# Staging of the routing rows through DRAM, their split reload into RS, and the waits of the filter matmuls

A Trainium2 kernel in raw Bass, reviewed for correctness before it was run.

## The reference

~~~python
import numpy as np
import jax
import jax.numpy as jnp
def _softmax(x, axis=-1):
    return jax.nn.softmax(x, axis=axis)
def _gelu(x):
    return jax.nn.gelu(x, approximate=True)
def _silu(x):
    return jax.nn.silu(x)
def _sigmoid(x):
    return jax.nn.sigmoid(x)
def _layernorm(x, axis=-1, eps=1e-05):
    m = jnp.mean(x, axis=axis, keepdims=True)
    v = jnp.var(x, axis=axis, keepdims=True)
    return (x - m) / jnp.sqrt(v + eps)
def _scatter_add(tgt, idx, src, axis=0):
    return tgt.at[idx].add(src)
def _segment_sum(src, seg, n):
    return jax.ops.segment_sum(src, seg, n)
kernel_name = 'mk_metaformer_d1_conv_nchw512_r4_1ee51f'
def setup_inputs(seed: int=0):
    np.random.seed(seed)
    _w = jnp.asarray
    def _rec_inputs():
        import jax
        import jax.numpy as jnp
        _gk = jax.random.key(seed)
        x = -0.000125 + 0.9999 * jax.random.normal(jax.random.fold_in(_gk, 1), (16, 128, 16, 16), jnp.float32)
        return x
    x = _rec_inputs()
    def _L0_conv_setup():
        import jax, jax.numpy as jnp
        import numpy as np
        from jax import lax
        DIM = 128
        MED = 2 * DIM
        NF = 4
        SIZE = 16
        FS = SIZE // 2 + 1
        HR = int(0.5 * DIM)
        HS = int(0.5 * DIM)
        B = 16
        def _conv1x1(x, w, b):
            return jnp.einsum('bchw,oc->bohw', x, w[:, :, 0, 0]) + b[None, :, None, None]
        def _conv3x3(x, w, b):
            return lax.conv_general_dilated(x, w, (1, 1), 'SAME') + b[None, :, None, None]
        key = jax.random.key(seed)
        ks = jax.random.split(key, 12)
        n = lambda k, shape, s=0.02: jax.random.normal(k, shape, jnp.float32) * s
        return dict(x=jax.random.normal(ks[0], (B, DIM, SIZE, SIZE), jnp.float32), w_pw1=n(ks[1], (MED, DIM)), w_pw2=n(ks[2], (DIM, MED)), star_scale=jnp.ones((1,), jnp.float32), star_bias=jnp.zeros((1,), jnp.float32), rw_fc1_w=n(ks[3], (HR, DIM, 1, 1)), rw_fc1_b=jnp.zeros((HR,), jnp.float32), rw_conv_w=n(ks[4], (HR, HR, 1, 1)), rw_conv_b=jnp.zeros((HR,), jnp.float32), rw_fc2_w=n(ks[5], (NF * MED, HR, 1, 1)), rw_fc2_b=jnp.zeros((NF * MED,), jnp.float32), sp_fc1_w=n(ks[6], (HS, DIM, 3, 3)), sp_fc1_b=jnp.zeros((HS,), jnp.float32), sp_fc2_w=n(ks[7], (NF * MED, HS, 3, 3)), sp_fc2_b=jnp.zeros((NF * MED,), jnp.float32), complex_weights=n(ks[8], (SIZE, FS, NF, 2), 0.02), spatial_weights=n(ks[9], (SIZE, SIZE, NF), 0.03))
    _L0_conv_all = _L0_conv_setup()
    _L0_conv_in = {k: v for k, v in _L0_conv_all.items() if k in ('w_pw1', 'w_pw2', 'star_scale', 'star_bias', 'rw_fc1_w', 'rw_fc1_b', 'rw_conv_w', 'rw_conv_b', 'rw_fc2_w', 'rw_fc2_b', 'sp_fc1_w', 'sp_fc1_b', 'sp_fc2_w', 'sp_fc2_b', 'complex_weights', 'spatial_weights')}
    del _L0_conv_all
    def _L0_ffn_setup():
        import jax, jax.numpy as jnp
        import numpy as np
        NUM_EXPERTS = 8
        TOP_K = 2
        key = jax.random.key(seed)
        ks = jax.random.split(key, 5)
        B, T, D, H, E = (8, 1024, 128, 384, NUM_EXPERTS)
        scale = 0.02
        x = jax.random.normal(ks[0], (B, T, D), dtype=jnp.float32)
        gate_w = jax.random.normal(ks[1], (E, D), dtype=jnp.float32) * scale
        w1 = jax.random.normal(ks[2], (E, H, D), dtype=jnp.float32) * scale
        w3 = jax.random.normal(ks[3], (E, H, D), dtype=jnp.float32) * scale
        w2 = jax.random.normal(ks[4], (E, D, H), dtype=jnp.float32) * scale
        return {'x': x, 'gate_w': gate_w, 'w1': w1, 'w3': w3, 'w2': w2}
    _L0_ffn_all = _L0_ffn_setup()
    _L0_ffn_in = {k: v for k, v in _L0_ffn_all.items() if k in ('gate_w', 'w1', 'w3', 'w2')}
    del _L0_ffn_all
    return {'x': x, 'L0_conv_w_pw1': _L0_conv_in['w_pw1'], 'L0_conv_w_pw2': _L0_conv_in['w_pw2'], 'L0_conv_star_scale': _L0_conv_in['star_scale'], 'L0_conv_star_bias': _L0_conv_in['star_bias'], 'L0_conv_rw_fc1_w': _L0_conv_in['rw_fc1_w'], 'L0_conv_rw_fc1_b': _L0_conv_in['rw_fc1_b'], 'L0_conv_rw_conv_w': _L0_conv_in['rw_conv_w'], 'L0_conv_rw_conv_b': _L0_conv_in['rw_conv_b'], 'L0_conv_rw_fc2_w': _L0_conv_in['rw_fc2_w'], 'L0_conv_rw_fc2_b': _L0_conv_in['rw_fc2_b'], 'L0_conv_sp_fc1_w': _L0_conv_in['sp_fc1_w'], 'L0_conv_sp_fc1_b': _L0_conv_in['sp_fc1_b'], 'L0_conv_sp_fc2_w': _L0_conv_in['sp_fc2_w'], 'L0_conv_sp_fc2_b': _L0_conv_in['sp_fc2_b'], 'L0_conv_complex_weights': _L0_conv_in['complex_weights'], 'L0_conv_spatial_weights': _L0_conv_in['spatial_weights'], 'L0_ffn_gate_w': _L0_ffn_in['gate_w'], 'L0_ffn_w1': _L0_ffn_in['w1'], 'L0_ffn_w3': _L0_ffn_in['w3'], 'L0_ffn_w2': _L0_ffn_in['w2']}
def reference(x, L0_conv_w_pw1, L0_conv_w_pw2, L0_conv_star_scale, L0_conv_star_bias, L0_conv_rw_fc1_w, L0_conv_rw_fc1_b, L0_conv_rw_conv_w, L0_conv_rw_conv_b, L0_conv_rw_fc2_w, L0_conv_rw_fc2_b, L0_conv_sp_fc1_w, L0_conv_sp_fc1_b, L0_conv_sp_fc2_w, L0_conv_sp_fc2_b, L0_conv_complex_weights, L0_conv_spatial_weights, L0_ffn_gate_w, L0_ffn_w1, L0_ffn_w3, L0_ffn_w2):
    import jax
    import jax.numpy as jnp
    def _L0_conv_ref(x, w_pw1, w_pw2, star_scale, star_bias, rw_fc1_w, rw_fc1_b, rw_conv_w, rw_conv_b, rw_fc2_w, rw_fc2_b, sp_fc1_w, sp_fc1_b, sp_fc2_w, sp_fc2_b, complex_weights, spatial_weights):
        import jax, jax.numpy as jnp
        import numpy as np
        from jax import lax
        DIM = 128
        MED = 2 * DIM
        NF = 4
        SIZE = 16
        FS = SIZE // 2 + 1
        HR = int(0.5 * DIM)
        HS = int(0.5 * DIM)
        B = 16
        def _conv1x1(x, w, b):
            return jnp.einsum('bchw,oc->bohw', x, w[:, :, 0, 0]) + b[None, :, None, None]
        def _conv3x3(x, w, b):
            return lax.conv_general_dilated(x, w, (1, 1), 'SAME') + b[None, :, None, None]
        Bn, _, H, W = x.shape
        r = jax.nn.relu(_conv1x1(x, rw_fc1_w, rw_fc1_b))
        r = jax.nn.relu(_conv1x1(r, rw_conv_w, rw_conv_b))
        r = _conv1x1(r, rw_fc2_w, rw_fc2_b)
        routeing = jax.nn.softmax(r.mean(axis=(2, 3)).reshape(Bn, NF, MED), axis=1)
        s = jax.nn.relu(_conv3x3(x, sp_fc1_w, sp_fc1_b))
        s = _conv3x3(s, sp_fc2_w, sp_fc2_b)
        spatial_routeing = jax.nn.softmax(s.mean(axis=(2, 3)).reshape(Bn, NF, MED), axis=1)
        xc = jnp.transpose(x, (0, 2, 3, 1))
        xp = jnp.einsum('bhwc,mc->bhwm', xc, w_pw1)
        xp = star_scale * jnp.square(jax.nn.relu(xp)) + star_bias
        xf = jnp.fft.rfft2(xp, axes=(1, 2), norm='ortho')
        cw = lax.complex(complex_weights[..., 0], complex_weights[..., 1])
        weight = jnp.einsum('bfc,hwf->bhwc', routeing.astype(cw.dtype), cw)
        spatial_weight = jnp.einsum('bfc,hwf->bhwc', spatial_routeing, spatial_weights)
        xs = jnp.fft.irfft2(xf * weight, s=(H, W), axes=(1, 2), norm='ortho')
        out = xp * spatial_weight + xs
        out = jnp.einsum('bhwm,dm->bhwd', out, w_pw2)
        return jnp.transpose(out, (0, 3, 1, 2))
    def _L0_ffn_ref(x, gate_w, w1, w3, w2):
        import jax, jax.numpy as jnp
        import numpy as np
        NUM_EXPERTS = 8
        TOP_K = 2
        B, T, D = x.shape
        E = gate_w.shape[0]
        xf = x.reshape(-1, D)
        N = xf.shape[0]
        gate_logits = xf @ gate_w.T
        weights, indices = jax.lax.top_k(gate_logits, TOP_K)
        weights = jax.nn.softmax(weights, axis=-1)
        combine = jnp.zeros((N, E), dtype=xf.dtype).at[jnp.arange(N)[:, None], indices].add(weights)
        out = jnp.zeros_like(xf)
        for e in range(E):
            h = jax.nn.silu(xf @ w1[e].T) * (xf @ w3[e].T)
            y = h @ w2[e].T
            out = out + combine[:, e:e + 1] * y
        return out.reshape(B, T, D)
    def _gn(v, G=32, eps=1e-05):
        B_, C_, H_, W_ = v.shape
        g = v.reshape(B_, G, C_ // G, H_, W_)
        m = jnp.mean(g, axis=(2, 3, 4), keepdims=True)
        s = jnp.var(g, axis=(2, 3, 4), keepdims=True)
        return ((g - m) / jnp.sqrt(s + eps)).reshape(v.shape)
    def _ln_c(v, eps=1e-06):
        m = jnp.mean(v, axis=1, keepdims=True)
        s = jnp.var(v, axis=1, keepdims=True)
        return (v - m) / jnp.sqrt(s + eps)
    def _ln_t(v, eps=1e-05):
        m = jnp.mean(v, axis=-1, keepdims=True)
        s = jnp.var(v, axis=-1, keepdims=True)
        return (v - m) / jnp.sqrt(s + eps)
    def _to_tokens(v):
        B_, C_, H_, W_ = v.shape
        return v.reshape(B_, C_, H_ * W_).transpose(0, 2, 1)
    def _from_tokens(t, like):
        B_, C_, H_, W_ = like.shape
        return t.transpose(0, 2, 1).reshape(B_, C_, H_, W_)
    x = x + _L0_conv_ref(_ln_c(x), L0_conv_w_pw1, L0_conv_w_pw2, L0_conv_star_scale, L0_conv_star_bias, L0_conv_rw_fc1_w, L0_conv_rw_fc1_b, L0_conv_rw_conv_w, L0_conv_rw_conv_b, L0_conv_rw_fc2_w, L0_conv_rw_fc2_b, L0_conv_sp_fc1_w, L0_conv_sp_fc1_b, L0_conv_sp_fc2_w, L0_conv_sp_fc2_b, L0_conv_complex_weights, L0_conv_spatial_weights)
    t = _to_tokens(x)
    t = t + _L0_ffn_ref(_ln_t(t), L0_ffn_gate_w, L0_ffn_w1, L0_ffn_w3, L0_ffn_w2)
    x = _from_tokens(t, x)
    return x
_drawn_inputs = setup_inputs
def setup_inputs(seed=0):
    import zlib
    import numpy as np
    out = dict(_drawn_inputs(seed))
    spreads = {'L0_conv_rw_fc1_b': (0.0, 0.8),
     'L0_conv_rw_conv_b': (0.0, 0.8),
     'L0_conv_rw_fc2_b': (0.0, 0.8),
     'L0_conv_sp_fc1_b': (0.0, 0.8),
     'L0_conv_sp_fc2_b': (0.0, 0.8)}
    factors = {'L0_conv_w_pw1': 8.0,
     'L0_conv_w_pw2': 8.0,
     'L0_conv_rw_fc1_w': 8.0,
     'L0_conv_rw_conv_w': 8.0,
     'L0_conv_rw_fc2_w': 8.0,
     'L0_conv_sp_fc1_w': 8.0,
     'L0_conv_sp_fc2_w': 8.0,
     'L0_conv_complex_weights': 8.0,
     'L0_conv_spatial_weights': 8.0,
     'L0_ffn_gate_w': 8.0,
     'L0_ffn_w1': 7.902,
     'L0_ffn_w3': 7.841,
     'L0_ffn_w2': 7.846}
    for name, (base, spread) in spreads.items():
        noise = np.random.default_rng([zlib.crc32(name.encode()), seed]).standard_normal(out[name].shape)
        drawn = base * np.exp(spread * noise) if base else spread * noise
        out[name] = jnp.asarray(drawn.astype(out[name].dtype))
    for name, factor in factors.items():
        out[name] = (out[name] * factor).astype(out[name].dtype)
    return out
~~~

## The kernel before

This version passed the check below.

Parts that the change does not touch are left out, as marked.

~~~python
from contextlib import ExitStack
import numpy as np
import concourse.bass as bass
from concourse import mybir
ALU = mybir.AluOpType
ACT = mybir.ActivationFunctionType
AX = mybir.AxisListType
F32 = mybir.dt.float32
F32R = mybir.dt.float32r
I32 = mybir.dt.int32
U32 = mybir.dt.uint32
F16 = mybir.dt.float16
ds = bass.ds
P = 128
DIM = 128
MED = 2 * DIM
NF = 4
SIZE = 16
FS = SIZE // 2 + 1
PIX = SIZE * SIZE
BATCH = 16
PAIRS = BATCH // 2
HALF = 64
TAPS = 9
PAD = SIZE + 2
NTOK = BATCH * PIX
TILES = NTOK // P
E = 8
HID = 384
HC = HID // P
SLOT_TILES = 2 * TILES + E
RUN_TILES = (2 * NTOK + E * (P - 1)) // P
BUFS = 8
AHEAD = 5
X_CHUNKS = (0, 1, 3, 5, PAIRS)
GROUPS = 4
GCOLS = 2 * TILES // GROUPS
EARLY = 4 * (PAIRS - 3)
LN_C_EPS = 1e-6
LN_T_EPS = 1e-5
def fourier_tables():
    h = np.arange(8)[:, None]
    w = np.arange(16)[None, :]
    forward = np.zeros((2, P, P), np.float64)
    inverse = np.zeros((2, P, P), np.float64)
    sel = np.zeros((2, 2, SIZE * FS, 2, P), np.float64)
    def at(ky, kx):
        return (ky % SIZE) * FS + kx
    for par in range(2):
        kys = range(par, SIZE, 2)
        full = [(ky, kx) for ky in kys for kx in range(1, 8)]
        full += [(ky, kx) for ky in kys if 0 < ky < 8 for kx in (0, 8)]
        real = [(ky, kx) for ky in kys if ky in (0, 8) for kx in (0, 8)]
        assert 2 * len(full) + len(real) == P
        for n, (ky, kx) in enumerate(full):
            th = (2 * np.pi / SIZE) * (ky * h + kx * w)
            re, im = n, n + 64
            forward[par, :, re] = np.cos(th).ravel()
            forward[par, :, im] = -np.sin(th).ravel()
            inverse[par, re] = 2 * np.cos(th).ravel() / PIX
            inverse[par, im] = -2 * np.sin(th).ravel() / PIX
# ... lines 62 to 65 left out
            for b, cr, ci in terms:
# ... lines 67 to 69 left out
                sel[1, 1, b, par, im] += ci
        for n, (ky, kx) in enumerate(real):
            row = (len(full) + n) if n < 2 else (64 + len(full) + n - 2)
            cs = np.cos((2 * np.pi / SIZE) * (ky * h + kx * w)).ravel()
# ... lines 74 to 101 left out
        for k in range(2):
            step(n * 2 + 1 + k, 1 - k)
    step(PAIRS - 1, 1)
def tile_loop(eng, step):
    for b in range(BUFS):
        step(b, b)
    with eng.Fori(1, SLOT_TILES // BUFS - 1) as n:
        for b in range(BUFS):
            step(n * BUFS + b, b)
    for b in range(RUN_TILES - (SLOT_TILES - BUFS)):
        step(SLOT_TILES - BUFS + b, b)
def first(i):
    return isinstance(i, int) and i == 0
def last(i, n):
    return isinstance(i, int) and i == n - 1
def deferred(i):
    return isinstance(i, int) and i >= PAIRS - 2
def flat(ap):
    return ap.rearrange("p a n -> p (a n)")
def metaformer(nc, io):
    with ExitStack() as ctx:
        def sb(name, shape, dt=F32):
            return ctx.enter_context(nc.sbuf_tensor(name, shape, dt))
        tn_dram = nc.dram_tensor("tn_dram", (NTOK, DIM), F32).ap()
        r_dram = nc.dram_tensor("r_dram", (2, 2, NF, PAIRS * 4 * P), F32).ap()
        y_dram = nc.dram_tensor("y_dram", (2 * NTOK + SLOT_TILES * P, DIM), F32).ap()
        ident = sb("ident", [P, P])
        fwd = sb("fwd", [P, 2, P])
        inv = sb("inv", [P, 2, PIX])
        sp1 = sb("sp1", [P, TAPS, HALF])
        rw1 = sb("rw1", [P, HALF])
        rwc = sb("rwc", [P, P])
        route1_b = sb("route1_b", [P, 3])
        route_b = sb("route_b", [P, 2 * NF * 2])
        wp1 = sb("wp1", [P, MED])
        wp2 = sb("wp2", [P, 2, DIM])
        star_sb = sb("star_sb", [P, 2])
        star_s, star_b = star_sb[:, 0:1], star_sb[:, 1:2]
        gate = sb("gate", [P, P])
        cw_a = sb("cw_a", [P, NF, 2])
        cw_b = sb("cw_b", [SIZE * FS - P, NF, 2])
        coef = sb("coef", [P, 6, P], F32R)
        coef_hl = sb("coef_hl", [NF, 2, 4 * P + PIX], F32R)
        sw_rows = sb("sw_rows", [NF, PIX])
        mhalf = sb("mhalf", [P, 4])
        var_eps = sb("var_eps", [P, 2, 4])
        table_probe = sb("table_probe", [P, 1])
        tri = sb("tri", [P, P], F16)
        ones = sb("ones", [P, P], F16)
        T = sb("T", [P, TILES, DIM])
# ... lines 152 to 170 left out
        rw_k = sb("rw_k", [P, P])
        lg = sb("lg", [P, 2, NF, 2, BATCH])
        lmax = sb("lmax", [P, 2, 32])
        lsum = sb("lsum", [P, 2, 32])
        r_hl = sb("r_hl", [P, 2, 2, P], F32R)
        RS = sb("RS", [P, 2, 2, PAIRS, P], F32R)
        q_word = sb("q_word", [1, SLOT_TILES // BUFS], I32)
# ... lines 178 to 182 left out
        with nc.sbuf_tensor("shared", [P, 7680], F32) as shared:
            pass
        sb("shared_low", [P, 7680 - E * HID])
        w3_hi = sb("w3_hi", [P, E * HID], F32R)
        rw2 = sb("rw2", [P, NF * MED])
        turned_b = sb("turned_b", [P, NF * MED])
        turned = [t[:].rearrange("p (e n) -> p e n", e=2) for t in (rw2, turned_b)]
        with nc.sbuf_tensor("star", [P, 2, PAIRS, 512], F32) as star, nc.sbuf_tensor("buf", [P, 8, 512], F32) as buf:
# ... lines 191 to 197 left out
        tnt = [buf[:, 4, :], buf[:, 5, :]]
        sp2 = shared[:, 0:5 * NF * MED].rearrange("p (t n) -> p t n", t=5)
        sel, sel_b = spec[:, 0, PAIRS - 2:PAIRS, :], spec[0:SIZE * FS - P, 1, PAIRS - 2:PAIRS, :]
        def area(tensor, first_col):
# ... lines 202 to 235 left out
        id_row, q_low, q_high = half_tables(GCOLS), half_tables(2 * TILES), half_tables(2 * TILES)
        hb = area(shared[:, :].bitcast(F16), 0)
        oh_s = [hb(P * GCOLS).rearrange("p (s n) -> p s n", n=GCOLS) for _ in range(2)]
        oh_j, oh_id = ([hb(SLOT_TILES * GCOLS).rearrange("p (j n) -> p j n", n=GCOLS) for _ in range(2)]
                       for _ in range(2))
        ff = area(shared[:, :], 0)
        xg, yo = ([ff(P) for _ in range(BUFS)] for _ in range(2))
        xgt = [[xgt_hl[:, u, h] for h in range(2)] for u in range(2)]
        silu, hid, hidt = ([ff(HID), ff(HID)] for _ in range(3))
        w1_hl = (RS[:].rearrange("p c g b m -> p (c g b m)")[:, 0:E * HID], w_lo[:, 0:E * HID])
        w3_hl = (w3_hi[:, :], w_lo[:, E * HID:2 * E * HID])
        w_chunks = [(n, c) for n in range(2) for c in range(E * HID // 512)]
        cc = area(star_area, 0)
        ya, yb = ([cc(512) for _ in range(PAIRS)] for _ in range(2))
        bank = [ctx.enter_context(nc.psum_tensor(f"bank{n}", [P, 512], F32)) for n in range(8)]
        ps_tr, ps_r, ps_pw, ps_x, ps_conv = bank[0], bank[1], bank[2:4], bank[4:6], bank[6:8]
        ps_w, ps_v, ps_y = bank[0:3], (bank[3:5], bank[5:7]), bank[7]
        ps_tot, ps_rank, ps_idx = bank[0], bank[1], bank[2]
        ps_lo = bank[3:7]
        p_x, p_y, p_h1, p_h3, p_ht = bank[0], bank[1], bank[2:4], bank[4:6], bank[6:8]
        S = {n: ctx.enter_context(nc.semaphore(n)) for n in (
            "ident_in consts_in tab_in x_in0 x_in1 x_in2 x_in3 route_in w1_in w3_in w2_in w_hi w_lo pad_zero coef_zero mhalf_set coef_ps "
            "coef_hi coef_lo coef_in a_stats a_aggr a_eps a_rstd a_norm a_tr a_xc a_xp a_pw a_conv a_rw1 a_relu_s "
            "a_relu_r a_rw2 a_rsum a_rows a_relu a_sq a_star a_fold a_dft a_spec r_cols r_full r_taps r_mm "
            "r_log r_max r_sub r_exp r_sum r_rec r_norm r_tr r_hi r_lo r_out0 r_out1 r_rows b_w b_sw b_p b_cross b_u b_y "
            "b_vt b_vts b_w2 b_t b_stats b_aggr b_eps b_rstd b_norm b_turned0 b_turned1 b_tn0 b_tn1 b_tr b_tnt "
            "b_gate b_logit q_iota q_zero q_tri q_dve q_ready q_exp_done q_count q_oh_tile q_oh_ready q_oh_used "
            "q_tables g_idx s_idx f_tr f_xh f_xt f_h f_silu f_act f_ht f_hts f_y f_ys "
            "w_neg w_dif rs_zero k_zero w_zero r_cat c_weighed c_sum c_done out_sent").split()}
        S.update({f"{n}{b}": ctx.enter_context(nc.semaphore(f"{n}{b}")) for n in ("g_x", "y_out") for b in range(BUFS)})
        S.update({f"c_in{i}": ctx.enter_context(nc.semaphore(f"c_in{i}")) for i in range(PAIRS)})
        def star_at(j, i):
            return flat(star[:, j, ds(i, 1), :])
        def spec_at(lo, hi, e, i):
            return flat(spec[lo:hi, e, ds(i, 1), :])
        def tokens(i):
            return T[:, ds(i * 4, 4), :]
        CONSTS = 16 * 8
        block = ctx.enter_context(nc.Block())
        @block.sync
        def _(sp):
            x_pairs = io["x"].rearrange("(i p q) c -> p i (q c)", p=P, q=4)
            consts = ((), ((wp1, "wp1"), (sp1, "sp1")), ((fwd, "fwd"),), ())
            for c in range(4):
                for dst, name in consts[c]:
                    sp.dma_start(dst[:], io[name]).then_inc(S["consts_in"], 16)
                i0, i1 = X_CHUNKS[c], X_CHUNKS[c + 1]
                sp.dma_start(T[:, 4 * i0:4 * i1, :].rearrange("p (i q) c -> p i (q c)", q=4), x_pairs[:, i0:i1, :])\
                    .then_inc(S[f"x_in{c}"], 16)
            for dst, name in ((inv, "inv"), (wp2, "wp2"), (route_b, "route_b"),
                              (sw_rows, "sw_rows"), (cw_a, "cw_a"), (cw_b, "cw_b")):
                sp.dma_start(dst[:], io[name]).then_inc(S["tab_in"], 16)
            sp.wait_ge(S["w_zero"], 3)
            sp.dma_start(gate[:, 0:E], io["gate"]).then_inc(S["tab_in"], 16)
            sp.dma_start(sel, io["sel_a"]).then_inc(S["tab_in"], 16)
            sp.dma_start(sel_b, io["sel_b"]).then_inc(S["tab_in"], 16)
            sp.dma_start(sp2[0:HALF, 0:5], io["sp2_even"]).then_inc(S["route_in"], 16)
            sp.dma_start(sp2[HALF:P, 0:4], io["sp2_odd"]).then_inc(S["route_in"], 16)
            for g in range(2):
                sp.dma_start(rw2[HALF * g:HALF * g + HALF], io["rw2"]).then_inc(S["route_in"], 16)
            sp.wait_ge(S["coef_zero"], 1)
            sp.wait_ge(S["coef_hi"], 2)
            sp.wait_ge(S["coef_lo"], 2)
            for r in range(4):
                sp.dma_start(coef[4 * r:4 * r + 4, 0:4, :].bitcast(F32), coef_hl[:, r // 2, 0:4 * P].rearrange(
                    "f (c k) -> f c k", c=4).bitcast(F32)).then_inc(S["coef_in"], 16)
                sp.dma_start(coef[16 + 4 * r:20 + 4 * r, 4:6, :].bitcast(F32), coef_hl[:, r // 2, 4 * P:4 * P + PIX].rearrange(
                    "f (c k) -> f c k", c=2).bitcast(F32)).then_inc(S["coef_in"], 16)
            sp.wait_ge(S["r_hi"], 1)
            sp.wait_ge(S["r_lo"], 1)
            for s in (1, 0):
                sp.dma_start(r_dram[s].rearrange("h f (x m) -> (f x) h m", m=P), r_hl[:, :, s, :].bitcast(F32))\
                    .then_inc(S[f"r_out{s}"], 16)
            sp.wait_ge(S["rs_zero"], 2)
            for s in (1, 0):
                sp.wait_ge(S[f"r_out{s}"], 16)
                for half in range(2):
                    r0 = 16 * (1 - s) + 8 * half
                    sp.dma_start(RS[r0:r0 + 8].rearrange("r c g b m -> r (c g b m)").bitcast(F32),
                                 r_dram[s].rearrange("h f n -> (h f) n")).then_inc(S["r_rows"], 16)
            def turn_spectrum(i, u):
                wait_apart(sp, S["a_spec"], i * 2 + 2)
                wait_done(sp, S["b_cross"], i * 2 - 2)
                for lo, hi in ((0, 64), (64, 0)):
                    sp.dma_start(turned[u][lo:lo + 64], spec[hi:hi + 64, :, ds(i, 1), :].rearrange("p e i n -> p e (i n)"))\
                        .then_inc(S[f"b_turned{u}"], 16)
            def store_tn(i, u):
                sp.wait_ge(S["b_norm"], i + 1)
                sp.dma_start(tn_dram[ds(i * (4 * P), 4 * P), :].rearrange("(p q) d -> p q d", p=P),
                             xn[:, u, :, :]).then_inc(S[f"b_tn{u}"], 16)
            sp.wait_ge(S["r_mm"], 1)
            for i in range(4):
                turn_spectrum(i, i % 2)
            def store_and_turn(i, u):
                store_tn(i, u)
                if i + 4 < PAIRS:
                    turn_spectrum(i + 4, u)
            for i in range(PAIRS - 2):
                store_and_turn(i, i % 2)
            sp.wait_ge(S["b_u"], 2 * PAIRS)
            sp.dma_start(w1s, io["w1"]).then_inc(S["w1_in"], 16)
            sp.dma_start(w3s, io["w3"]).then_inc(S["w3_in"], 16)
            store_tn(PAIRS - 2, 0)
            store_tn(PAIRS - 1, 1)
            sp.wait_ge(S["b_cross"], 2 * PAIRS)
            sp.dma_start(w2s, io["w2"]).then_inc(S["w2_in"], 16)
            for b in range(BUFS):
                sp.wait_ge(S[f"y_out{b}"], 16 * len(range(b, RUN_TILES, BUFS)))
            y_pairs = y_dram[0:2 * NTOK, :].rearrange("(k i p q) d -> k i p (q d)", k=2, p=P, q=4)
            for i in range(PAIRS):
                for k, y in enumerate((ya[i], yb[i])):
                    sp.dma_start(y, y_pairs[k, i])\
                        .then_inc(S[f"c_in{i}"], 16)
        @block.gpsimd
        def _(pool):
# ... lines 351 to 380 left out
            pool.affine_select(out=tri[:, :], in_=tri[:, :], compare_op=ALU.is_ge, fill=0.0, base=0,
                               pattern=[[-1, P]], channel_multiplier=1).then_inc(S["q_tri"], 1)
            rs_flat = RS[:].rearrange("p c g b m -> p (c g b m)").bitcast(F32)
            pool.memset(rs_flat[:, 0:2048], 0.0).then_inc(S["rs_zero"], 1)
            phase_a(1, 1)
# ... lines 386 to 394 left out
            pool.wait_ge(S["r_taps"], 2)
            for ap, pat, base, cm in (
                    (q_rev.rearrange("p (t e) -> p t e", e=E), [[0, TILES], [-1, E]], E, 0),
                    (id_row.rearrange("p (i q) -> p i q", q=4), [[4 * P, GCOLS // 4], [1, 4]], 1, 4),
# ... lines 399 to 402 left out
                    (q_jtok.rearrange("p (e j) -> p e j", e=E), [[0, E], [P, SLOT_TILES]], 0, 0)):
                pool.iota(ap, pat, base=base, channel_multiplier=cm,
                          allow_small_or_imprecise_dtypes=True).then_inc(S["q_iota"], 1)
            pool.memset(q_one, 1.0).then_inc(S["q_iota"], 1)
# ... lines 407 to 409 left out
            def spatial(i, u):
                for j in range(2):
                    pool.wait_ge(S["b_sw"], i * 2 + j + 1)
                    wait_done(pool, S["b_vt"], i * 2 - 2)
                    pool.tensor_tensor(u_c[u][j], star_at(j, i), sw_c[j], ALU.mult).then_inc(S["b_u"], 1)
            def spectral(i, u):
                for e in range(2):
                    pool.wait_ge(S["b_cross"], i * 2 + e + 1)
                    wait_done(pool, S["b_vt"], i * 2 - 2)
                    pool.tensor_tensor(y_c[u][e], prod[e], cross[e], ALU.add).then_inc(S["b_y"], 1)
            def phase_b(i, u):
                if not last(i, PAIRS):
                    spatial(i + 1, 1 - u)
                if not first(i):
                    inv_std("b_aggr", "b_eps", "b_rstd", LN_T_EPS, i - 1, 1 - u)
                if not last(i, PAIRS):
# ... lines 426 to 432 left out
            def gather(j):
                wait_done(pool, S["f_tr"], j - BUFS + 1)
                pool.indirect_dma_start(xg[j % BUFS], None, tn_dram, bass.IndirectOffsetOnAxis(
                    ap=idx_gather[:, j:j + 1], axis=0)).then_inc(S[f"g_x{j % BUFS}"], 16)
            def scatter(j):
                pool.wait_ge(S["f_ys"], j + 1)
                pool.indirect_dma_start(y_dram, bass.IndirectOffsetOnAxis(ap=idx_scatter[:, j:j + 1], axis=0),
                                        yo[j % BUFS], None).then_inc(S[f"y_out{j % BUFS}"], 16)
            pool.wait_ge(S["g_idx"], 1)
# ... lines 442 to 457 left out
        def _(act):
# ... lines 459 to 493 left out
                act.wait_ge(S["a_conv"], i + 1)
                act.activation(s_all[:, ds(i, 1), :, :].rearrange("p o a b -> p (o a b)"), ps_conv[u][:, 0:PIX],
                               ACT.Relu, bias=route1_b[:, 0:1]).then_inc(S["a_relu_s"], 1)
                act.wait_ge(S["a_rw1"], i + 1)
                act.activation(r1[:, :], ps_r[:, 0:PIX], ACT.Relu, bias=route1_b[:, 1:2]).then_inc(S["a_relu_r"], 1)
                if not last(i, PAIRS):
                    image(i + 1, 1 - u)
                act.wait_ge(S["a_rw2"], i + 1)
                act.activation(r2[:, :], ps_r[:, 0:PIX], ACT.Relu, bias=route1_b[:, 2:3],
                               accum_out=rsum[:, ds(i, 1)]).then_inc(S["a_rsum"], 1)
            act.wait_ge(S["pad_zero"], 1)
            image(0, 0)
            act.wait_ge(S["consts_in"], CONSTS)
            pair_loop(act, phase_a)
            act.wait_ge(S["coef_ps"], 1)
            act.activation(coef_hl[:, 0, 0:4 * P], ps_x[0][0:NF, :], ACT.Copy).then_inc(S["coef_hi"], 1)
            act.activation(coef_hl[:, 0, 4 * P:4 * P + PIX], sw_rows[:, :], ACT.Copy).then_inc(S["coef_hi"], 1)
            act.wait_ge(S["r_sub"], 1)
            lg_flat = lg[:].rearrange("p s f c b -> p (s f c b)")
            act.activation(lg_flat, lg_flat, ACT.Exp).then_inc(S["r_exp"], 1)
            star_relu(PAIRS - 1)
            act.wait_ge(S["r_tr"], 1)
            act.activation(r_hl[:, 0, :, :].rearrange("p s m -> p (s m)"), ps_tr[:, 0:2 * P], ACT.Copy)\
                .then_inc(S["r_hi"], 1)
            star_square(PAIRS - 1)
            def spatial(i):
                for j in range(2):
                    act.wait_ge(S["b_w"], i * 6 + j + 1)
                    wait_done(act, S["b_u"], i * 2 + j - 1)
                    act.activation(sw_c[j], ps_w[j][:, :], ACT.Copy).then_inc(S["b_sw"], 1)
            def branch_copy(i, u, m):
                act.wait_ge(S["b_vt"], i * 2 + m + 1)
                wait_done(act, S["b_w2"], i - 1)
                act.activation(vt_c[u][m], ps_v[u][m][:, :], ACT.Copy).then_inc(S["b_vts"], 1)
            def gate_copy(i, u):
                act.wait_ge(S["b_tr"], i + 1)
                wait_done(act, S["b_gate"], i - 1)
                act.activation(tnt[u], ps_v[1 - u][0][:, :], ACT.Copy).then_inc(S["b_tnt"], 1)
            def phase_b(i, u):
                if not last(i, PAIRS):
                    spatial(i + 1)
                branch_copy(i, u, 0)
                if not isinstance(i, int) or 2 <= i < PAIRS - 1:
                    gate_copy(i - 2, u)
                branch_copy(i, u, 1)
            spatial(0)
            filter_loop(act, phase_b)
            def weight_high(n):
                act.wait_ge(S[("w1_in", "w3_in")[n]], 16)
                act.wait_ge(S["b_w"], 6 * PAIRS)
                if n == 1:
                    act.wait_ge(S["b_vt"], 2 * PAIRS)
# ... lines 546 to 571 left out
            def step(j, u):
# ... lines 573 to 576 left out
                act.activation(silu[u], p_h1[u][:, 0:HID], ACT.Silu).then_inc(S["f_silu"], 1)
                if not first(j):
                    hidden_copy(j - 1, 1 - u)
            x_high(0, 0)
            tile_loop(act, lambda j, b: step(j, b % 2))
            hidden_copy(RUN_TILES - 1, (RUN_TILES - 1) % 2)
            def weigh(i):
                act.wait_ge(S[f"c_in{i}"], 32)
                for t in range(4):
                    cols = slice(t * DIM, (t + 1) * DIM)
                    op = act.activation(ya[i][:, cols], ya[i][:, cols], ACT.Copy,
                                        scale=mix[:, 0, 4 * i + t:4 * i + t + 1])
                op.then_inc(S["c_weighed"], 1)
# ... lines 590 to 599 left out
        def _(pe):
# ... lines 601 to 649 left out
            n = 0
            for part in range(2):
                for cw, table in ((cw_a, sel), (cw_b, sel_b)):
                    mm = pe.matmul(ps_x[0][0:NF, :], cw[:, :, part], table[:, part, :], start=(n == 0), stop=(n == 3))
                    n += 1
            mm.then_inc(S["coef_ps"], 1)
            pe.wait_ge(S["route_in"], 64)
            pe.wait_ge(S["w_zero"], 3)
            pe.wait_ge(S["r_cat"], 6)
            pe.wait_ge(S["a_xp"], PAIRS)
            pe.wait_ge(S["a_relu_s"], PAIRS)
            pe.wait_ge(S["a_rsum"], PAIRS)
            for k in range(2 * NF):
                block_k = slice(k % 4 * P, (k % 4 + 1) * P)
                for t in range(5):
                    pe.matmul(ps_conv[k // 4][:, block_k], sp2[:, t, k * P:(k + 1) * P], tap_k[:, t, :],
                              start=(t == 0), stop=(t == 4))
                mm = pe.matmul(bank[k // 4][:, block_k], rw2[:, k * P:(k + 1) * P], rw_k[:, :], start=True, stop=True)
            mm.then_inc(S["r_mm"], 1)
            star_matmul(PAIRS - 1, 1)
            pe.wait_ge(S["coef_lo"], 2)
            forward(PAIRS - 2, 0)
            pe.wait_ge(S["r_norm"], 1)
            for s in range(2):
                mm = pe.transpose(ps_tr[:, s * P:(s + 1) * P], lg[:, s].rearrange("p f c b -> p (f c b)"),
                                  ident[:, :])
            mm.then_inc(S["r_tr"], 1)
            pe.wait_ge(S["coef_in"], 16 * 8)
            pe.wait_ge(S["r_rows"], 16 * 4)
            pe.wait_ge(S["a_relu"], 2 * PAIRS)
            ring = (4, 5, 0, 2, 1, 3)
            def filters(i, order):
                free = ((("b_cross", i * 2 - 1),), (("b_p", i * 2),), (("b_cross", i * 2),),
                        (("b_sw", i * 2 + 1),), (("b_sw", i * 2 + 2),), (("b_p", i * 2 + 1),))
                for n in order:
                    for name, count in free[n]:
                        wait_done(pe, S[name], count)
                    pe.matmul(ps_w[n % 3][:, :], coef[:, ring[n], :],
                              RS[:, :, :, ds(i, 1), :].rearrange("r c g b m -> r g c (b m)"), start=True, stop=True)\
                        .then_inc(S["b_w"], 1)
            def branch(i, u, m):
                pe.wait_ge(S["b_u"], i * 2 + 2)
                if not isinstance(i, int) or i >= 3:
                    if m == 0:
                        pe.wait_ge(S["b_tnt"], i - 2)
                    else:
                        pe.wait_ge(S["b_logit"], i - 2)
                wait_done(pe, S["b_vts"], i * 2 - 3 + m)
                for g in range(2):
                    for j in range(2):
                        pe.matmul(ps_v[u][m][:, (2 * g + j) * P:(2 * g + j + 1) * P],
                                  u_c[u][j][:, g * MED + m * P:g * MED + (m + 1) * P], ident[:, :],
                                  start=(g == 0 and j == 0), stop=False, is_transpose=True)
                pe.wait_ge(S["b_y"], i * 2 + 2)
                for e in range(2):
                    for g in range(2):
                        mm = pe.matmul(ps_v[u][m][:, g * PIX:(g + 1) * PIX],
                                       y_c[u][e][:, g * MED + m * P:g * MED + (m + 1) * P], inv[:, e, :],
                                       start=False, stop=(e == 1 and g == 1))
# ... lines 709 to 729 left out
            def phase_b(i, u):
                lagging = not isinstance(i, int) or 2 <= i < PAIRS - 1
                if not last(i, PAIRS):
                    filters(i + 1, (0, 1, 2))
                if not first(i):
                    project(i - 1, 1 - u)
                if not last(i, PAIRS):
# ... lines 737 to 753 left out
            def weight_rest(k):
                n, c = w_chunks[k]
                cols = slice(c * 512, (c + 1) * 512)
                pe.wait_ge(S["w_hi"], n + 1)
                wait_done(pe, S["w_lo"], k - 3)
                pe.matmul(ps_lo[k % 4][:, :], ident[:, :], (w1s, w3s)[n][:, cols], start=True, stop=False)
                pe.matmul(ps_lo[k % 4][:, :], nident[:, :], (w1_hl, w3_hl)[n][0][:, cols], start=False, stop=True)\
                    .then_inc(S["w_dif"], 1)
            pe.wait_ge(S["w_neg"], 1)
# ... lines 763 to 795 left out
            def step(j, b):
# ... lines 797 to 799 left out
                if b == 0:
                    word = pe.snap(word_reg, min_val=0, max_val=E ** (BUFS + 2) - 1)
                    held[:] = [(word // E ** k) % E for k in range(BUFS + 2)]
                cols = ds(held[b] * HID, HID)
                pe.wait_ge(S["f_xt"], j + 1)
                wait_done(pe, S["f_act"], j - 1)
                for n, (xs, ws) in enumerate(((0, 0), (0, 1), (1, 0))):
                    for psum, w_hl in ((p_h1[u], w1_hl), (p_h3[u], w3_hl)):
                        mm = pe.matmul(psum[:, 0:HID], xgt[u][xs], w_hl[ws][:, cols], start=(n == 0), stop=(n == 2))
                mm.then_inc(S["f_h"], 1)
                if b == 2 and (not isinstance(j, int) or j + BUFS < RUN_TILES):
                    pe.reg_load(word_reg, tile_experts[0:1, ds((j - b) // BUFS + 1, 1)])
                if not first(j):
                    turn(j - 1, 1 - u)
                if not isinstance(j, int) or j >= 2:
# ... lines 815 to 828 left out
        def _(dve):
# ... lines 830 to 852 left out
            def phase_a(i, u):
                if first(i):
                    dve.wait_ge(S["consts_in"], CONSTS)
                if not deferred(i):
# ... lines 857 to 891 left out
            for g in range(2):
                half, cols = slice(HALF * g, HALF * g + HALF), slice(PAIRS * g, PAIRS * g + PAIRS)
                dve.tensor_copy(tap_k[0:HALF, 0:5, cols], taps[half, 0:TAPS:2, :]).then_inc(S["r_cat"], 1)
                dve.tensor_copy(tap_k[HALF:P, 0:4, cols], taps[half, 1:TAPS:2, :]).then_inc(S["r_cat"], 1)
                dve.tensor_copy(rw_k[half, cols], rsum[half, :]).then_inc(S["r_cat"], 1)
            dve.wait_ge(S["coef_hi"], 2)
            dve.tensor_tensor(coef_hl[:, 1, 0:4 * P], ps_x[0][0:NF, :], coef_hl[:, 0, 0:4 * P].bitcast(F32),
                              ALU.subtract).then_inc(S["coef_lo"], 1)
            dve.tensor_tensor(coef_hl[:, 1, 4 * P:4 * P + PIX], sw_rows[:, :],
# ... lines 901 to 903 left out
            for s, banks in ((0, ps_conv), (1, bank[0:2])):
                for h in range(2):
                    dve.scalar_tensor_tensor(
                        out=lg[:, s].rearrange("p f c b -> p (f c) b")[:, 4 * h:4 * h + 4],
                        in0=banks[h][:, :].rearrange("p (k n) -> p k n", k=4)[:, :, 0:BATCH], scalar=1.0 / PIX,
                        in1=route_b[:, 8 * s + 4 * h:8 * s + 4 * h + 4].unsqueeze(2).to_broadcast([P, 4, BATCH]),
                        op0=ALU.mult, op1=ALU.add).then_inc(S["r_log"], 1)
            lg_f = lg[:].rearrange("p s f c b -> p s f (c b)")
            dve.wait_ge(S["r_log"], 4)
            dve.tensor_reduce(lmax[:, :, :], lg_f.rearrange("p s f r -> p s r f"), AX.X, ALU.max)\
                .then_inc(S["r_max"], 1)
            dve.wait_ge(S["r_max"], 1)
            dve.tensor_tensor(lg_f, lg_f, lmax[:, :, :].unsqueeze(2).to_broadcast([P, 2, NF, 32]), ALU.subtract)\
                .then_inc(S["r_sub"], 1)
            dve.wait_ge(S["r_exp"], 1)
            dve.tensor_reduce(lsum[:, :, :], lg_f.rearrange("p s f r -> p s r f"), AX.X, ALU.add)\
                .then_inc(S["r_sum"], 1)
            dve.wait_ge(S["r_sum"], 1)
            dve.reciprocal(lmax[:, :, :], lsum[:, :, :]).then_inc(S["r_rec"], 1)
            dve.wait_ge(S["r_rec"], 1)
            dve.tensor_tensor(lg_f, lg_f, lmax[:, :, :].unsqueeze(2).to_broadcast([P, 2, NF, 32]), ALU.mult)\
                .then_inc(S["r_norm"], 1)
            spectrum_copy(PAIRS - 2)
            dve.wait_ge(S["r_hi"], 1)
            dve.tensor_tensor(r_hl[:, 1, :, :].rearrange("p s m -> p (s m)"), ps_tr[:, 0:2 * P],
                              r_hl[:, 0, :, :].rearrange("p s m -> p (s m)").bitcast(F32), ALU.subtract)\
                .then_inc(S["r_lo"], 1)
            star_scale(PAIRS - 1)
            def filter_products(i, u, e):
                n_p, n_s = (2, 3) if e == 0 else (4, 5)
                dve.wait_ge(S["b_w"], i * 6 + n_p + 1)
                wait_done(dve, S["b_y"], i * 2 + e - 1)
                dve.tensor_tensor(prod[e], spec_at(0, P, e, i), ps_w[n_p % 3][:, :], ALU.mult)\
                    .then_inc(S["b_p"], 1)
                dve.wait_ge(S["b_w"], i * 6 + n_s + 1)
                dve.wait_ge(S[f"b_turned{u}"], (i - u) * 16 + 32)
                dve.tensor_tensor(cross[e], turned[u][:, e, :], ps_w[n_s % 3][:, :], ALU.mult)\
                    .then_inc(S["b_cross"], 1)
            def residual(i, u):
                dve.wait_ge(S["b_w2"], i + 1)
# ... lines 944 to 965 left out
            def top_two(t0, t1):
                n = t1 - t0
                def part(a):
                    return by_tile(a)[:, t0:t1]
                source = logits[:, t0:t1, :]
                for k in range(2):
                    then(dve.tensor_reduce(q_m[k][:, t0:t1], source, AX.X, ALU.max))
                    then(dve.tensor_tensor(part(q_eq), source, over_experts(q_m[k][:, t0:t1], n), ALU.is_equal))
                    then(dve.tensor_tensor(part(q_val), part(q_eq), part(q_rev), ALU.mult))
                    then(dve.tensor_reduce(q_c[:, t0:t1], part(q_val), AX.X, ALU.max))
                    then(dve.tensor_tensor(part(q_oh[k]), part(q_rev), over_experts(q_c[:, t0:t1], n), ALU.is_equal))
                    if k == 0:
                        then(dve.scalar_tensor_tensor(out=part(q_l2), in0=part(q_oh[0]), scalar=-3.0e38, in1=source,
                                                      op0=ALU.mult, op1=ALU.add))
                        source = part(q_l2)
            def phase_b(i, u):
                if not last(i, PAIRS):
                    filter_products(i + 1, 1 - u, 0)
                if not first(i):
                    residual(i - 1, 1 - u)
                if not last(i, PAIRS):
                    filter_products(i + 1, 1 - u, 1)
                else:
                    dve.wait_ge(S["q_iota"], 8 + BUFS)
                    dve.wait_ge(S["b_logit"], PAIRS - 3)
                    top_two(0, EARLY)
                if not first(i):
                    normalise_tokens(i - 1, 1 - u)
                if not isinstance(i, int) or 2 <= i < PAIRS - 1:
# ... lines 995 to 1034 left out
            for g in range(GROUPS):
                u, cols = g % 2, slice(g * GCOLS, (g + 1) * GCOLS)
                wait_done(dve, S["q_oh_used"], g - 1)
                dve.tensor_tensor(oh_j[u], tile_row, q_high[:, cols].unsqueeze(1).to_broadcast(
                    [P, SLOT_TILES, GCOLS]), ALU.is_equal).then_inc(S["q_oh_tile"], 1)
                dve.tensor_tensor(oh_s[u], slot_row, q_low[:, cols].unsqueeze(1).to_broadcast(
                    [P, P, GCOLS]), ALU.is_equal)
                dve.wait_ge(S["q_oh_tile"], g + 1)
# ... lines 1043 to 1103 left out
def layouts(x, L0_conv_w_pw1, L0_conv_w_pw2, L0_conv_star_scale, L0_conv_star_bias, L0_conv_rw_fc1_w,
# ... lines 1105 to 1108 left out
    forward, inverse, sel = fourier_tables()
    cw = L0_conv_complex_weights.reshape(SIZE * FS, NF, 2)
    route_b = np.stack([L0_conv_sp_fc2_b.reshape(NF, 2, P), L0_conv_rw_fc2_b.reshape(NF, 2, P)])
    return {
        "x": c(x.transpose(0, 2, 3, 1).reshape(PAIRS, 4, P, DIM).transpose(0, 2, 1, 3).reshape(NTOK, DIM)),
# ... lines 1114 to 1119 left out
        "route1_b": c(np.tile(np.stack([L0_conv_sp_fc1_b, L0_conv_rw_fc1_b, L0_conv_rw_conv_b], axis=1), (2, 1))),
        "route_b": c(route_b.transpose(3, 0, 1, 2).reshape(P, 16)),
        "sp2_even": c(L0_conv_sp_fc2_w.transpose(1, 2, 3, 0).reshape(HALF, TAPS, NF * MED)[:, 0::2]),
        "sp2_odd": c(L0_conv_sp_fc2_w.transpose(1, 2, 3, 0).reshape(HALF, TAPS, NF * MED)[:, 1::2]),
        "rw2": c(L0_conv_rw_fc2_w[:, :, 0, 0].T),
        "wp1": c(L0_conv_w_pw1.T),
# ... lines 1126 to 1128 left out
        "cw_a": c(cw[:P]), "cw_b": c(cw[P:]),
        "sw_rows": c(L0_conv_spatial_weights.reshape(PIX, NF).T),
        "w1": c(L0_ffn_w1.transpose(2, 0, 1).reshape(DIM, E * HID)),
        "w3": c(L0_ffn_w3.transpose(2, 0, 1).reshape(DIM, E * HID)),
        "w2": c(L0_ffn_w2.reshape(E, DIM, HC, P).transpose(3, 2, 0, 1).reshape(P, HC, E * DIM)),
    }
def kernel(**inputs):
# ... lines 1136 to 1139 left out
    io = {k: nc.dram_tensor(f"in_{k}", a.shape, mybir.dt.from_np(a.dtype), kind="ExternalInput").ap()
          for k, a in arrays.items()}
    io["out"] = nc.dram_tensor("out", (NTOK, DIM), F32, kind="ExternalOutput").ap()
# ... lines 1143 to 1147 left out
~~~

## The change

The change shortens the path from the routing softmax to the first filter matmul. The hi/lo routing rows are written to DRAM twice, so that r_dram already holds the 32-row layout of RS, and the two halves are stored from the SP and ACT queues in parallel. RS is then loaded by two DMAs split by image pair instead of four split by row. The tensor engine starts its filters once pairs 0 and 1 have landed and waits for the rest only at pair 2.

~~~diff
--- before.py
+++ after.py
@@ -33,8 +33,9 @@
 BUFS = 8
 AHEAD = 5
 X_CHUNKS = (0, 1, 3, 5, PAIRS)
 GROUPS = 4
+RS_PAIRS = 2
 GCOLS = 2 * TILES // GROUPS
 EARLY = 4 * (PAIRS - 3)
 LN_C_EPS = 1e-6
 LN_T_EPS = 1e-5
@@ -122,9 +123,9 @@
     with ExitStack() as ctx:
         def sb(name, shape, dt=F32):
             return ctx.enter_context(nc.sbuf_tensor(name, shape, dt))
         tn_dram = nc.dram_tensor("tn_dram", (NTOK, DIM), F32).ap()
-        r_dram = nc.dram_tensor("r_dram", (2, 2, NF, PAIRS * 4 * P), F32).ap()
+        r_dram = nc.dram_tensor("r_dram", (2, 2, 2, NF, PAIRS * 4 * P), F32).ap()
         y_dram = nc.dram_tensor("y_dram", (2 * NTOK + SLOT_TILES * P, DIM), F32).ap()
         ident = sb("ident", [P, P])
         fwd = sb("fwd", [P, 2, P])
         inv = sb("inv", [P, 2, PIX])
@@ -256,9 +257,9 @@
         S = {n: ctx.enter_context(nc.semaphore(n)) for n in (
             "ident_in consts_in tab_in x_in0 x_in1 x_in2 x_in3 route_in w1_in w3_in w2_in w_hi w_lo pad_zero coef_zero mhalf_set coef_ps "
             "coef_hi coef_lo coef_in a_stats a_aggr a_eps a_rstd a_norm a_tr a_xc a_xp a_pw a_conv a_rw1 a_relu_s "
             "a_relu_r a_rw2 a_rsum a_rows a_relu a_sq a_star a_fold a_dft a_spec r_cols r_full r_taps r_mm "
-            "r_log r_max r_sub r_exp r_sum r_rec r_norm r_tr r_hi r_lo r_out0 r_out1 r_rows b_w b_sw b_p b_cross b_u b_y "
+            "r_log r_max r_sub r_exp r_sum r_rec r_norm r_tr r_hi r_lo r_out0 r_out1 r_rows0 r_rows1 b_w b_sw b_p b_cross b_u b_y "
             "b_vt b_vts b_w2 b_t b_stats b_aggr b_eps b_rstd b_norm b_turned0 b_turned1 b_tn0 b_tn1 b_tr b_tnt "
             "b_gate b_logit q_iota q_zero q_tri q_dve q_ready q_exp_done q_count q_oh_tile q_oh_ready q_oh_used "
             "q_tables g_idx s_idx f_tr f_xh f_xt f_h f_silu f_act f_ht f_hts f_y f_ys "
             "w_neg w_dif rs_zero k_zero w_zero r_cat c_weighed c_sum c_done out_sent").split()}
@@ -302,18 +303,18 @@
                 sp.dma_start(coef[16 + 4 * r:20 + 4 * r, 4:6, :].bitcast(F32), coef_hl[:, r // 2, 4 * P:4 * P + PIX].rearrange(
                     "f (c k) -> f c k", c=2).bitcast(F32)).then_inc(S["coef_in"], 16)
             sp.wait_ge(S["r_hi"], 1)
             sp.wait_ge(S["r_lo"], 1)
-            for s in (1, 0):
-                sp.dma_start(r_dram[s].rearrange("h f (x m) -> (f x) h m", m=P), r_hl[:, :, s, :].bitcast(F32))\
-                    .then_inc(S[f"r_out{s}"], 16)
+            for copy in range(2):
+                sp.dma_start(r_dram[0, copy].rearrange("h f (x m) -> (f x) h m", m=P), r_hl[:, :, 1, :].bitcast(F32))\
+                    .then_inc(S["r_out1"], 16)
             sp.wait_ge(S["rs_zero"], 2)
-            for s in (1, 0):
-                sp.wait_ge(S[f"r_out{s}"], 16)
-                for half in range(2):
-                    r0 = 16 * (1 - s) + 8 * half
-                    sp.dma_start(RS[r0:r0 + 8].rearrange("r c g b m -> r (c g b m)").bitcast(F32),
-                                 r_dram[s].rearrange("h f n -> (h f) n")).then_inc(S["r_rows"], 16)
+            sp.wait_ge(S["r_out1"], 32)
+            sp.wait_ge(S["r_out0"], 32)
+            rows_to = RS[0:32].rearrange("r c g b m -> r (c g) (b m)").bitcast(F32)
+            rows_from = r_dram.rearrange("s d h f (x n) -> (s d h f) x n", x=4)
+            for part, cols in enumerate((slice(0, RS_PAIRS * P), slice(RS_PAIRS * P, PAIRS * P))):
+                sp.dma_start(rows_to[:, :, cols], rows_from[:, :, cols]).then_inc(S[f"r_rows{part}"], 16)
             def turn_spectrum(i, u):
                 wait_apart(sp, S["a_spec"], i * 2 + 2)
                 wait_done(sp, S["b_cross"], i * 2 - 2)
                 for lo, hi in ((0, 64), (64, 0)):
@@ -514,8 +515,12 @@
             star_relu(PAIRS - 1)
             act.wait_ge(S["r_tr"], 1)
             act.activation(r_hl[:, 0, :, :].rearrange("p s m -> p (s m)"), ps_tr[:, 0:2 * P], ACT.Copy)\
                 .then_inc(S["r_hi"], 1)
+            act.wait_ge(S["r_lo"], 1)
+            for copy in range(2):
+                act.dma_start(r_dram[1, copy].rearrange("h f (x m) -> (f x) h m", m=P), r_hl[:, :, 0, :].bitcast(F32))\
+                    .then_inc(S["r_out0"], 16)
             star_square(PAIRS - 1)
             def spatial(i):
                 for j in range(2):
                     act.wait_ge(S["b_w"], i * 6 + j + 1)
@@ -674,14 +679,16 @@
                 mm = pe.transpose(ps_tr[:, s * P:(s + 1) * P], lg[:, s].rearrange("p f c b -> p (f c b)"),
                                   ident[:, :])
             mm.then_inc(S["r_tr"], 1)
             pe.wait_ge(S["coef_in"], 16 * 8)
-            pe.wait_ge(S["r_rows"], 16 * 4)
+            pe.wait_ge(S["r_rows0"], 16)
             pe.wait_ge(S["a_relu"], 2 * PAIRS)
             ring = (4, 5, 0, 2, 1, 3)
             def filters(i, order):
                 free = ((("b_cross", i * 2 - 1),), (("b_p", i * 2),), (("b_cross", i * 2),),
                         (("b_sw", i * 2 + 1),), (("b_sw", i * 2 + 2),), (("b_p", i * 2 + 1),))
+                if first(i - RS_PAIRS):
+                    pe.wait_ge(S["r_rows1"], 16)
                 for n in order:
                     for name, count in free[n]:
                         wait_done(pe, S[name], count)
                     pe.matmul(ps_w[n % 3][:, :], coef[:, ring[n], :],
~~~

## The check

The check is the build for the chip, then a run in the instruction-level simulator with its race detector on. The run must end, and the outputs must be finite and agree with the reference within bounds. The ways it can end:

A. it passes
B. a data race: two accesses to the same memory (SBUF, PSUM or DRAM) that nothing orders, a PSUM bank conflict among them
C. a semaphore race: a wait that different increments can meet, or an increment or clear that is not ordered with a wait and can change what the wait sees
D. deadlock or hang: instructions wait on each other for ever, whether the build finds the cycle, the simulator stops, or the run times out
E. NaN or inf turns up in an output or on the way
F. wrong values: finite, but they differ from the reference by more than the check allows
G. a read of memory that was never written or still holds another tile's data, or an access out of bounds
H. the build refuses the kernel: no space, an operand or instruction that the hardware rules do not allow, or a check of the builder such as low-precision accumulation
I. the chip stops the program with an error

## The review, before the run

**Row layout.** Formerly `r0 = 16 * (1 - s) + 8 * half` put s=1 in rows 0–15 and s=0 in rows 16–31, each as two copies of (h f). Now `r_dram[0, copy]` takes `r_hl[:, :, 1, :]` and `r_dram[1, copy]` takes `r_hl[:, :, 0, :]`. The view `(s d h f) x n` gives rows 0–7 and 8–15 from s=1, and 16–23 and 24–31 from s=0. This matches the coef rows, which are unchanged.

**Column layout.** A row of r_dram is 4096 floats ordered c, g, b, m. With x=4, x is (c g) and n is (b m), 1024 floats. RS merges the same way: c steps 2048 and g steps 1024. The column slices are 0:256 (pairs 0 and 1) and 256:1024 (pairs 2–7). Together they cover every column once, so no element of rows 0–31 is missed. Both sides are [32, 4, 256] or [32, 4, 768]. The F32R destination is still bitcast to F32, so no cast is asked of an SP DMA.

**r_hl into the ACT DMA.** The DMA reads the high part, written by ACT itself, and the low part, written by DVE. ACT waits only on r_lo. DVE waits `r_hi` before the subtract that raises r_lo, so r_lo ≥ 1 also proves that the ACT write has completed. SP still waits on both.

**r_dram, write then read.** Two stores raise r_out1 to 32 and two raise r_out0 to 32. SP waits for 32 on each before reading. Each wait is for the full sum, so neither store's partial count can satisfy it. The four destinations are disjoint.

**RS, zero then load.** `sp.wait_ge(S["rs_zero"], 2)` stays ahead of both loads.

**RS, load then matmul.** This place deserves the least trust. `first(i - RS_PAIRS)` is true only for a Python integer 2; a symbolic 2 would skip the wait.
- filters(2) is called from phase_b(1).
- ACT's `not isinstance(i, int) or 2 <= i < PAIRS - 1` calls `gate_copy(i - 2, u)`, so a symbolic i must be at least 2, or pair −1 would be copied.
- The visible loop tail, `step(n * 2 + 1 + k, 1 - k)` then `step(PAIRS - 1, 1)`, fits a loop over 3..6 with 0, 1 and 2 unrolled. The `i >= 3` test in branch agrees.
- So trip 1 is an integer, the wait is emitted, and PE's program order covers every later pair.

filters(0) and filters(1) read bytes 0–1023 of each 4096-byte block. The second load writes bytes 1024–4095. They share partitions but no byte. Only a detector working on bounding ranges would object.

**RS reused for weights.** ACT waits `b_w` ≥ 6 * PAIRS = 48 before w1 goes into RS. Those matmuls follow the r_rows1 wait, so the second load has finished by then.

**PSUM.** Filters reuse bank 0, from which DVE read ps_tr. The chain r_lo, r_out0 and r_out1, the load, r_rows0 still orders that read before the filters.

**Deadlock.** ACT now waits r_lo before `star_square(PAIRS - 1)`. On DVE, r_lo comes after `spectrum_copy(PAIRS - 2)` and before `star_scale(PAIRS - 1)`, which is the consumer of that square. The copy needs `forward(PAIRS - 2, 0)`, which PE issues before the transposes that ACT has already waited for. No cycle forms. SP waits on ACT, DVE, GpSimd and its own stores here, and none of them needs r_rows at that point.

**Build.** The named list gives 116 semaphores; with the numbered ones that is 140, below the 256 on the core, of which some are reserved. A plain DMA from ACT is allowed (Trainium skill, "DMA: Bandwidth & Descriptors"). Two-integer indexing of an AP already appears in `y_pairs[k, i]`. The old name r_rows occurs in no shown line after the edit; its only shown users were the SP loads and the one PE wait.

**Numerics.** The same values reach the same rows.

A 89%, B 4%, C 1%, D 2%, E 0.5%, F 1.5%, G 0.5%, H 1%, I 0.5%

Forecast: A

## The result

The version passed the check. It also gave the right result on a Trainium2 chip.

## Which parts matter

Each of these was run through the same check:

- the change without its part at lines 306 to 315 (from `for s in (1, 0):`) of the kernel before: was refused by the build ("ValueError: Input dims and shape must have the same length. input_dims = [["h"], ["f"], ["x", "m"]], input_shape = [2, 2, 4, 4096] /   line 1150, in kernel: metaformer(nc, io) /   line 276, in metaformer: @block.sync")
- the change without its part at lines 518 to 518 (from `star_square(PAIRS - 1)`) of the kernel before: deadlocked ("DeadlockException: Deadlock detected! / simulate(): machine quiescent with 16 timeline(s) still parked — deadlock: /   core 0 I-1234: parked on SemWait { wait: SyncWait { sync_type: semaphore, id: 160, ant_name: Some("b_w"), wait_mode: sem_ge_imm, wait_value: Some(1), wait_reg: None }, receive_overhead_ns: 8 }")

## Why

**Order of the rows.** `r_dram` became `(2, 2, 2, NF, PAIRS * 4 * P)`, and its view `(s d h f) x n` has to produce the rows that the unchanged `coef` rows expect. The old code put s=1 at `r0` 0 and 8, and s=0 at 16 and 24. The new code stores `r_hl[:, :, 1, :]` at `r_dram[0, copy]` and `r_hl[:, :, 0, :]` at `r_dram[1, copy]`, so rows 0–15 and 16–31 hold the same data as before. Swapping the two indices would exchange the two routings and give finite wrong values (not run).

The run without the SP part shows that the new shape and its users are tied. The old `r_dram[s].rearrange("h f (x m) -> (f x) h m", m=P)` meets four dims, and the build refuses with `input_shape = [2, 2, 4, 4096]`.

**Stores on two queues.** Each load now takes all 32 rows, so it needs both routings. SP issues its two stores, then waits `sp.wait_ge(S["r_out1"], 32)` and `sp.wait_ge(S["r_out0"], 32)`. The second count comes only from the two ACT stores, 2 × 16.

With the ACT part left out, the simulator deadlocked.
- In code order, SP's wait for `r_out0` stands before its RS loads.
- PE's wait for `r_rows0` follows its last routing transpose and precedes the filters.
- ACT's `spatial(0)` follows `star_square(PAIRS - 1)`, and its first wait is `i * 6 + j + 1` = 1 on `b_w`.

With no store to raise `r_out0`, SP issues no load, PE issues no filter, and `b_w` stays below 1. The printed message, `Some("b_w")` with wait value 1, fits that ACT wait. The message lists no other timeline, so the SP and PE links come from the code.

**r_hl before the ACT stores.** ACT waits `r_lo`. DVE raises it after waiting `r_hi`, so both halves of `r_hl` are complete. A wait on `r_hi` alone would leave the low half open to a race (not run).

**ACT stopping before the last square.** DVE raises `r_lo` after `spectrum_copy(PAIRS - 2)` and before `star_scale(PAIRS - 1)`. The copy's input, `forward(PAIRS - 2, 0)`, is issued on PE before the transposes that raise `r_tr`, which ACT has already waited for. Had the DVE subtract stood after `star_scale(PAIRS - 1)`, ACT and DVE could have waited on each other (not run; the body of `star_scale` is left out above).

**The split load.** Columns 0:256 and 256:1024 of each (c, g) block cover all eight pairs without overlap. `filters(0)` and `filters(1)` read only the first range, after `r_rows0`. `filters(2)` is preceded by the `r_rows1` wait, provided that i is a Python integer there; `first` is false for a symbolic index.

Each load also has its own semaphore. A shared one with a wait for 16 could be met by part counts of both loads (not run).

**Not settled.** No run dropped the `r_rows1` wait, and the loop header that decides where i is an integer is not visible. No time gained is shown.

## On a chip

The version also gave the right result on a Trainium2 chip, so the arithmetic and this ordering held there at least once. One right run on a chip does not by itself show that an ordering holds under every DMA timing: the Trainium skill ("DMA: Bandwidth & Descriptors") says that one queue does not order two DMAs and that only the full semaphore count means the data has landed. Here the code waits for full counts on every new transfer.

## The review in hindsight

The forecast of A was right. The deciding step was the one on the split load: it saw that `first(i - RS_PAIRS)` emits a wait only for an integer 2. It then used `gate_copy(i - 2, u)` and the `i >= 3` test in `branch` to argue that trip 1 of `phase_b` is unrolled. That closed the one place where the second load could have gone unwaited, as far as the visible lines allow.

The store accounting was also worked with numbers, 32 and 32, and the deadlock run agrees that the ACT stores are needed for SP's wait.

One small gap is real. The PSUM paragraph treats only bank 0, while `ps_w` is `bank[0:3]`. Bank 1 was read by DVE before `r_norm`, and bank 2 belongs to `ps_pw`, with the kept wait on `a_relu`. These waits are unchanged by the edit, so the gap did not affect the outcome.

## What to carry to other kernels

When a DMA store moves to another engine's queue, check that the new issuer waits for every producer of the source and that the reader's wait equals the sum of the stores; with the store absent, the reader's whole chain stops. When one load is split so that compute can start early, give each part its own semaphore and find the first consumer of the later part, including whether a wait emitted under a Python condition really appears on that trip. When a DRAM scratch tensor gains a dimension, change every user's view with it.
